# A change to a kernel

A Trainium2 kernel in Tile for eight cores. Each change is traced through the code before it is run; then its result is given, and at the end why.

## The inputs

From the reference program:

~~~python
kernel_name = 'mk_adj_resnorm_d2_adj_r2_4a912c'
~~~

The reference program's inputs, by name, type and shape, before any split over the cores:

~~~text
x: bfloat16 [5120, 64]
adj: bfloat16 [5120, 5120]
L0_gnn_W_u: bfloat16 [64, 64]
L0_gnn_diag_u: bfloat16 [2048]
L0_gnn_par_u: bfloat16 [2]
L0_gnn_W_i: bfloat16 [64, 64]
L0_gnn_diag_i: bfloat16 [3072]
L0_gnn_par_i: bfloat16 [2]
L0_gnn_ln_gamma: bfloat16 [64]
L0_gnn_ln_beta: bfloat16 [64]
L1_gnn_t: bfloat16 [1]
L1_gnn_B: bfloat16 [64, 64]
L1_gnn_W1: bfloat16 [65, 128]
L1_gnn_b1: bfloat16 [128]
L1_gnn_W2: bfloat16 [128, 64]
L1_gnn_b2: bfloat16 [64]
~~~

## The kernel

This version passes the check below.

~~~python
import concourse.bass as bass
import concourse.tile as tile
from concourse import mybir
from concourse.masks import make_identity
BF = mybir.dt.bfloat16
F32 = mybir.dt.float32
ALU = mybir.AluOpType
ACT = mybir.ActivationFunctionType
AX = mybir.AxisListType
N = 5120
D = 64
NC = 8
R = N // NC
P = 128
K = R // P
T = N // P
NU = 2048
TU = NU // P
E1 = D + 1
WARM = (5, 1, 0, 1, 2)
LEAD = 8
CHUNKS = (3,) + (2,) * 18 + (1,)
Q = T // NC
WARM_IN = (1, 1, 1, 1, 2)
FR = 4
def input_shard_spec():
    return {
        "adj": (("core_a", "core_b", "hbm"), None),
        "x": (("core_a", "core_b", "hbm"), None),
    }
ORDER = """
lt2 lo2 lt3 lo3 w0 lt4 lo4 w1 lt5 lo5 w2 lt6 lo6 w3 lt7 lo7 w4 z.0 z.8 zo0 zsend0 z.9 z.10 z.11 lt8 lo8 z.12
lt9 lo9 z.13 lt10 lo10 z.14 lt11 lo11 z.15 lt12 lo12 zo1 zsend1 z.16 lt13 lo13 z.17 lt14 lo14 z.18 lt15 lo15
z.19 lt16 lo16 z.20 lt17 lo17 z.21 lt18 lo18 z.22 lt19 lo19 z.23 lt20 lo20 zo2 zsend2 zr0 zg0 z.24 lt21 lo21
z.25 lt22 lo22 z.26 lt23 lo23 z.27 lt24 lo24 zr1 zg1 z.28 lt25 lo25 z.29 lt26 lo26 z.30 lt27 lo27 z.31 lt28
lo28 zo3 zsend3 z.32 lt29 lo29 z.33 lt30 lo30 z.34 lt31 lo31 z.35 lt32 lo32 zr2 zg2 z.36 lt33 lo33 z.37 lt34
lo34 z.38 lt35 lo35 z.39 lt36 lo36 lt38 zo4 lt37 lt39 lo38 zsend4 lo37 zr3 h00 h20 zr4 h10 zg3 h01 lo39 h11
zg4 h02 bt h03 bto h12 h04 hbias h13 sq0 hbo h14 r10 tg0 h21 tg1 h22 y0 sq1 h23 b0 r11 h24 a0 y1 h30 r20 sq2
b1 h31 n0 r12 h32 tg2 a1 f0 y2 h33 r21 fo0 h34 b2 n1 p0 h40 a2 sq3 po0 f1 h41 r13 bsend0 tg3 r22 h42 fo1 y3
h43 n2 p1 b3 h44 po1 a3 f2 s01 sq4 fo2 bsend1 r14 s00 tg4 r23 p2 s03 y4 hid0 n3 s04 b4 po2 s14 a4 bsend2 r24
s10 tanh f3 n4 s11 fo3 s02 lift p3 f4 s12 po3 fo4 s24 bsend3 th0 s20 drop1 p4 drop0 hid3 s22 po4 drop3 th3 in1
in0 in2 bsend4 s21 drop4 rsq drop2 s34 io0 s31 s30 gb1 gb2 in4 s41 gb0 in3 s44 b31 s40 io3 a31 s32 r31 b30 s42
n31 gb3 gb4 s13 a30 b32 xsend1 r30 s23 b34 a32 s33 a34 n30 r32 s43 r34 xsend0 n32 n34 xsend2 b33 xsend4 a33
r33 n33 xsend3
"""
ON_ACT = """
lo3 lo5 lo8 lo10 lo13 lo15 lo18 lo20 lo23 lo25 lo28 lo30 lo33 lo35 fo1 po1 lo37 lo38 zo0 zo1 zo2 zo3 zo4
""".split()
STORES = (1, 0, 4, 2, 3)
def kernel(tc, ins, outs):
    nc = tc.nc
    out = outs[0]
    x, adj = ins["x"], ins["adj"]
    groups = [list(range(NC))]
    q = tc.keep_in_program_order
    def bc(v, n):
        return v.unsqueeze(1).broadcast_to([P, n, D])
    with (
        tc.sbuf_pool(name="big", bufs=1) as big,
        tc.sbuf_pool(name="cst", bufs=1) as cst,
        tc.sbuf_pool(name="wk", bufs=1) as wk,
        tc.psum_pool(name="ps", bufs=1) as ps,
    ):
        bank = [ps.tile([P, 512], F32, name=f"bank{i}") for i in range(8)]
        dgr = cst.tile([T, P], BF, name="dgr")
        q(nc.gpsimd.dma_start(out=dgr[TU:T, :], in_=ins["L0_gnn_diag_i"][:].rearrange("(t p) -> t p", p=P)))
        q(nc.gpsimd.dma_start(out=dgr[0:TU, :], in_=ins["L0_gnn_diag_u"][:].rearrange("(t p) -> t p", p=P)))
        ident = cst.tile([P, P], BF, name="ident")
        make_identity(nc, ident[:])
        xx = cst.tile([P, K, 2, D], BF, name="xx")
        xo = xx[:, :, 0, :]
        w_sb = cst.tile([P, D], BF, name="w_sb")
        par = cst.tile([P, 2, 2], BF, name="par")
        a_sb = big.tile([P, K, N], BF, name="a_sb")
        vecs = cst.tile([P, 3, D], BF, name="vecs")
        b_sb = cst.tile([P, P], BF, name="b_sb")
        w1 = cst.tile([P, P], BF, name="w1")
        w1b = cst.tile([2, P], BF, name="w1b")
        tb = cst.tile([2, 1], BF, name="tb")
        w2 = cst.tile([P, D], BF, name="w2")
        a_view = adj[:, :].rearrange("(k p) c -> p k c", p=P)
        def load_a(i):
            lo, hi = sum(CHUNKS[:i]) * P, sum(CHUNKS[:i + 1]) * P
            q(nc.sync.dma_start(out=a_sb[:, :, lo:hi], in_=a_view[:, :, lo:hi]))
        q(nc.sync.dma_start(out=xo, in_=x[:, :].rearrange("(k p) f -> p k f", p=P)))
        load_a(0)
        q(nc.sync.dma_start(out=w_sb[0:D, :], in_=ins["L0_gnn_W_u"][:, :]))
        q(nc.sync.dma_start(out=w_sb[D:P, :], in_=ins["L0_gnn_W_i"][:, :]))
        for j, nm in enumerate(("L0_gnn_par_u", "L0_gnn_par_i")):
            q(nc.sync.dma_start(out=par[:, j, :], in_=ins[nm][:].unsqueeze(0).broadcast_to([P, 2])))
        small = [(vecs[:, j, :], ins[nm][:].unsqueeze(0).broadcast_to([P, D])) for j, nm in
                 enumerate(("L0_gnn_ln_gamma", "L0_gnn_ln_beta", "L1_gnn_b2"))]
        small += [(b_sb[0:D, 0:D], ins["L1_gnn_B"][:, :]), (w1[0:D, :], ins["L1_gnn_W1"][0:D, :]), (w2[:], ins["L1_gnn_W2"][:, :])]
        nc.scalar.preload_act_table(ACT.Abs_reciprocal_sqrt)
        zero = cst.tile([P, 512], BF, name="zero")
        q(nc.vector.memset(zero[:], 0.0))
        q(nc.vector.memset(b_sb[:], 0.0))
        q(nc.vector.memset(w1[:], 0.0))
        q(nc.vector.memset(tb[:], 1.0))
        side = cst.tile([P, T], F32, name="side")
        q(nc.vector.memset(side[:], 0.0))
        q(nc.vector.memset(side[0:D, 0:TU], 1.0))
        q(nc.vector.memset(side[D:P, TU:T], 1.0))
        cpar = cst.tile([P, T], F32, name="cpar")
        q(nc.vector.memset(cpar[:], 1.0))
        eps = cst.tile([P, 1], F32, name="eps")
        q(nc.vector.memset(eps[:], 1e-5))
        e_own = cst.tile([P, K, D], BF, name="e_own")
        at = big.tile([P, T, K, P], BF, name="at")
        zp_sb = [cst.tile([P, NC, D], BF, name=f"zp_sb{i}") for i in range(Q)]
        zr = [cst.tile([P, NC, D], BF, name=f"zr{i}") for i in range(Q)]
        zs = [cst.tile([P, D], BF, name=f"zs{i}") for i in range(Q)]
        zf = [cst.tile([P, NC, E1], BF, name=f"zf{i}") for i in range(Q)]
        for f in zf:
            q(nc.vector.memset(f[:, :, D:E1], 1.0))
        bT = cst.tile([P, D], BF, name="bT")
        x1 = cst.tile([P, K, P], BF, name="x1")
        q(nc.vector.memset(x1[:], 0.0))
        hb = cst.tile([P, 1], F32, name="hb")
        pid_v = nc.vector.partition_id()
        for i in range(1, len(CHUNKS)):
            load_a(i)
            if i >= 9 and small:
                dst, src = small.pop(0)
                q(nc.sync.dma_start(out=dst, in_=src))
        if True:
            zp = [bank[3 - i % 2][:].rearrange("p (r f) -> p r f", f=D) for i in range(Q)]
            pts = [b[:, 0:R // 2].bitcast(BF).rearrange("p (c r) -> p c r", r=P) for b in bank]
            def transpose_tile(t):
                pt = pts[4 + t % 4]
                for k in range(K):
                    q(nc.tensor.transpose(pt[:, k, :], a_sb[:, k, t * P:(t + 1) * P], ident[:]))
            def transpose_out(t, vector):
                pt = pts[4 + t % 4]
                if vector:
                    q(nc.vector.tensor_copy(at[:, t, :, :], pt))
                else:
                    q(nc.scalar.copy(at[:, t, :, :], pt))
            def z_tile(t):
                for k in range(K):
                    q(nc.tensor.matmul(zp[t // NC][:, t % NC, :], lhsT=a_sb[:, k, t * P:(t + 1) * P], rhs=e_own[:, k, :],
                                       start=(k == 0), stop=(k == K - 1)))
            def z_out(i):
                if f"zo{i}" in ON_ACT:
                    q(nc.scalar.copy(zp_sb[i][:], zp[i]))
                else:
                    q(nc.vector.tensor_copy(zp_sb[i][:], zp[i]))
            pw, pd = bank[0], bank[1]
            idle = pd[:]
            def warm(n):
                for _ in range(n):
                    q(nc.tensor.matmul(idle, lhsT=zero[:, 0:P], rhs=zero[:], start=True, stop=True))
            warm(WARM[0])
            psx = bank[2][:].bitcast(BF)
            xT = cst.tile([P, K, P], BF, name="xT")
            q(nc.vector.tensor_copy(xx[:, :, 1, :], xo))
            for k in range(K):
                q(nc.tensor.transpose(psx[:, k * P:(k + 1) * P], xx[:, k, :, :].rearrange("p j f -> p (j f)"), ident[:]))
            xs = cst.tile([P, K], F32, name="xs")
            q(nc.vector.tensor_reduce(xs[:], xo, axis=AX.X, op=ALU.add))
            xc = cst.tile([P, K, D], F32, name="xc")
            q(nc.vector.scalar_tensor_tensor(xc[:], xs[:].unsqueeze(2).broadcast_to([P, K, D]), -1.0 / D, xo,
                                             op0=ALU.mult, op1=ALU.add))
            q(nc.vector.tensor_tensor(xT[:], psx[:, 0:R].rearrange("f (k p) -> f k p", p=P),
                                      side[:, bass.ds(pid_v * K, K)].unsqueeze(2).broadcast_to([P, K, P]), op=ALU.mult))
            ws = cst.tile([P, 1], F32, name="ws")
            q(nc.vector.tensor_reduce(ws[:], w_sb[:], axis=AX.X, op=ALU.add))
            wc = cst.tile([P, D], BF, name="wc")
            q(nc.vector.scalar_tensor_tensor(wc[:], ws[:].broadcast_to([P, D]), -1.0 / D, w_sb[:], op0=ALU.mult, op1=ALU.add))
            parf = cst.tile([P, 2, 2], F32, name="parf")
            q(nc.gpsimd.tensor_copy(parf[:], par[:]))
            for j, (lo, hi) in enumerate(((0, TU), (TU, T))):
                q(nc.gpsimd.tensor_scalar(cpar[:, lo:hi], cpar[:, lo:hi], parf[:, j, 0:1], parf[:, j, 1:2], op0=ALU.mult, op1=ALU.mult))
            warm(WARM[1])
            for t in (0, 1):
                transpose_tile(t)
                transpose_out(t, False)
            psd = psx[:, R:R + T]
            q(nc.tensor.transpose(psd, dgr[:, :], ident[0:T, 0:T]))
            warm(WARM[2])
            for k in range(K):
                q(nc.tensor.matmul(pw[:, k * D:(k + 1) * D], lhsT=xT[:, k, :], rhs=wc[:], start=True, stop=True))
            dgc = cst.tile([P, K], F32, name="dgc")
            q(nc.vector.tensor_tensor(dgc[:], psd[:, bass.ds(pid_v * K, K)], cpar[:, bass.ds(pid_v * K, K)], op=ALU.mult))
            for k in range(K):
                q(nc.vector.scalar_tensor_tensor(e_own[:, k, :], pw[:, k * D:(k + 1) * D], dgc[:, k:k + 1], xc[:, k, :],
                                                 op0=ALU.mult, op1=ALU.add))
            q(nc.gpsimd.dma_start(out=w1b[0:1, :], in_=ins["L1_gnn_W1"][D:D + 1, :]))
            q(nc.gpsimd.dma_start(out=w1b[1:2, :], in_=ins["L1_gnn_b1"][:].unsqueeze(0)))
            q(nc.gpsimd.dma_start(out=tb[0:1, :], in_=ins["L1_gnn_t"][:].unsqueeze(0)))
            res2 = wk.tile([P, K, D], F32, name="res2")
            gam = wk.tile([P, E1], F32, name="gam")
            q(nc.gpsimd.memset(gam[:, D:E1], 1.0))
            q(nc.gpsimd.tensor_copy(gam[:, 0:D], vecs[:, 0, :]))
            q(nc.gpsimd.tensor_tensor(res2[:], xo, bc(vecs[:, 1, :], K), op=ALU.add))
            q(nc.gpsimd.tensor_tensor(res2[:], res2[:], xo, op=ALU.add))
        xg = [wk.tile([P, NC, D], BF, name=f"xg{k}") for k in range(K)]
        fin = [wk.tile([P // FR, NC, FR * D], BF, name=f"fin{k}") for k in range(K)]
        x1T = wk.tile([P, K, P], BF, name="x1T")
        xb = wk.tile([P, K, D], BF, name="xb")
        hg = wk.tile([P, K, E1], F32, name="hg")
        y = wk.tile([P, K, D], F32, name="y")
        st = wk.tile([P, K, 6], F32, name="st")
        mv = wk.tile([P, 3, K, 2], F32, name="mv")
        rs = wk.tile([P, 3, K], F32, name="rs")
        sq = wk.tile([P, K, D], F32, name="sq")
        base = wk.tile([P, K, D], BF, name="base")
        x1p = wk.tile([P, K, D], F32, name="x1p")
        nb = wk.tile([P, K, D], F32, name="nb")
        hT = wk.tile([P, K, P], BF, name="hT")
        x2 = wk.tile([P, K, D], BF, name="x2")
        cc = None
        if True:
            hb_ = [bank[i] for i in (0, 1, 2, 4, 3)]
            hs = [b[:, 0:E1] for b in hb_]
            gs = [b[:, 0:D] for b in hb_]
            def copy(name, dst, src):
                if name in ON_ACT:
                    q(nc.scalar.copy(dst, src))
                else:
                    q(nc.vector.tensor_copy(dst, src))
            def z_send(i):
                inc = cc.remote_dma_broadcast_einops(zr[i][:], zp_sb[i][:], remote_sem=cc.sems[i],
                                                     rearrange="R P S F -> S P R F")
                cc.wait_inc(cc.sems[i], inc, acquire=[zr[i][:]])
            def z_sum(i):
                with nc.allow_low_precision("A^T e is stored as bf16"):
                    q(nc.vector.tensor_reduce(zs[i][:], zr[i][:].rearrange("p r f -> p f r"), axis=AX.X, op=ALU.add))
            def z_gather(i):
                inc = cc.remote_dma_broadcast_einops(zf[i][:, :, 0:D], zs[i][:], remote_sem=cc.sems[Q + i],
                                                     repeat="R p f -> S p R f")
                cc.wait_inc(cc.sems[Q + i], inc, acquire=[zf[i][:, :, 0:D]])
            def h_part(k, i):
                for r in range(NC):
                    q(nc.tensor.matmul(hs[k], lhsT=at[:, i * NC + r, k, :], rhs=zf[i][:, r, :],
                                       start=(i == 0 and r == 0), stop=(i == Q - 1 and r == NC - 1)))
            def square(k):
                q(nc.scalar.activation(sq[:, k, :], hs[k][:, 0:D], ACT.Square, accum_out=mv[:, 0, k, 0:1]))
            def times_gamma(k):
                q(nc.vector.tensor_tensor(hg[:, k, :], hs[k], gam[:], op=ALU.mult))
            def rstd(j, k, var, scale):
                q(nc.scalar.activation(rs[:, j, k:k + 1], var, ACT.Abs_reciprocal_sqrt, bias=eps[:], scale=scale))
            def residual(k):
                q(nc.vector.scalar_tensor_tensor(y[:, k, :], hg[:, k, 0:D], rs[:, 0, k:k + 1], res2[:, k, :],
                                                 op0=ALU.mult, op1=ALU.add))
            def bn(k, src):
                q(nc.vector.bn_stats(out=st[:, k, :], in_=src))
            def bn2(j, k):
                q(nc.vector.bn_aggr(out=mv[:, j, k, :], in_=st[:, k, :]))
            def norm2(k):
                q(nc.vector.tensor_scalar(x1[:, k, 0:D], y[:, k, :], mv[:, 1, k, 0:1], rs[:, 1, k:k + 1],
                                          op0=ALU.subtract, op1=ALU.mult))
            flips = [bank[7][:, (k % 2) * D:(k % 2 + 1) * D].bitcast(BF) for k in range(K)]
            def flip_b():
                q(nc.tensor.transpose(bank[7][:, 3 * D:4 * D].bitcast(BF), b_sb[:], ident[:]))
            def flip_b_out():
                q(nc.vector.tensor_copy(bT[:], bank[7][:, 3 * D:4 * D].bitcast(BF)[:, 0:D]))
            def flip(k):
                q(nc.tensor.transpose(flips[k], x1[:, k, :], ident[:]))
            def flip_out(k):
                copy(f"fo{k}", x1T[:, k, :], flips[k])
            xm = [bank[6][:, k * D:(k + 1) * D] for k in range(K)]
            def proj(k):
                q(nc.tensor.matmul(xm[k], lhsT=x1T[:, k, :], rhs=bT[:], start=True, stop=True))
            def proj_out(k):
                copy(f"po{k}", xb[:, k, :], xm[k])
            def xb_send(k):
                inc = cc.remote_dma_broadcast_einops(xg[k][:], xb[:, k, :], remote_sem=cc.sems[k], repeat="R p f -> S p R f")
                cc.wait_inc(cc.sems[k], inc, acquire=[xg[k][:]])
            def spread(c, k):
                last = order.index(f"s{c}{k}") > order.index(f"gb{k}")
                for r in range(NC):
                    q(nc.tensor.matmul(gs[k], lhsT=at[:, r * K + c, k, :], rhs=xg[c][:, r, :],
                                       start=(c == 0 and r == 0), stop=(last and c == K - 1 and r == NC - 1)))
            def spread_base(k):
                last = order.index(f"gb{k}") > order.index(f"s{K - 1}{k}")
                q(nc.tensor.matmul(gs[k], lhsT=ident[:], rhs=base[:, k, :], start=False, stop=last))
            def z_first():
                for t in range(LEAD):
                    z_tile(t)
            hid = {0: bank[5][:, 0:3 * P], 3: bank[7][:, 2 * P:4 * P]}
            def hidden(lo, hi):
                q(nc.tensor.matmul(hid[lo], lhsT=w1[:], rhs=x1T[:, lo:hi, :].rearrange("f k p -> f (k p)"),
                                   start=True, stop=True))
            def hidden_out(lo, hi):
                q(nc.scalar.activation(hT[:, lo:hi, :].rearrange("h k p -> h (k p)"), hid[lo], ACT.Tanh, bias=hb[:]))
            def hidden_bias():
                q(nc.tensor.matmul(bank[7][:, 2 * D:2 * D + 1], lhsT=w1b[:], rhs=tb[:], start=True, stop=True))
            def hidden_bias_out():
                q(nc.vector.tensor_copy(hb[:], bank[7][:, 2 * D:2 * D + 1]))
            def table(f):
                q(nc.scalar.preload_act_table(f))
            pu = bank[5][:, 0:K * D]
            def lift():
                q(nc.gpsimd.tensor_tensor(x1p[:], x1[:, :, 0:D], bc(vecs[:, 2, :], K), op=ALU.add))
            def drop(k):
                q(nc.vector.scalar_tensor_tensor(nb[:, k, :], xb[:, k, :], hg[:, k, D:E1], x1p[:, k, :],
                                                 op0=ALU.mult, op1=ALU.subtract))
            def intra(k):
                q(nc.tensor.matmul(pu[:, k * D:(k + 1) * D], lhsT=hT[:, k, :], rhs=w2[:], start=True, stop=True))
            def intra_out(lo, hi):
                q(nc.vector.tensor_tensor(base[:, lo:hi, :].rearrange("p k f -> p (k f)"), pu[:, lo * D:hi * D],
                                          nb[:, lo:hi, :].rearrange("p k f -> p (k f)"), op=ALU.subtract))
            def norm3(k):
                q(nc.vector.tensor_scalar(x2[:, k, :], gs[k], mv[:, 2, k, 0:1], rs[:, 2, k:k + 1],
                                          op0=ALU.subtract, op1=ALU.mult))
            def x_send(k):
                inc = cc.remote_dma_broadcast_einops(fin[k][:], x2[:, k, :], remote_sem=cc.sems[K + k],
                                                     repeat="R (p i) f -> S p R (i f)", sizes={"i": FR})
                cc.wait_inc(cc.sems[K + k], inc, acquire=[fin[k][:]])
            steps = {"lift": (lift,), "bt": (flip_b,), "bto": (flip_b_out,), "hbias": (hidden_bias,), "hbo": (hidden_bias_out,), "tanh": (table, ACT.Tanh), "hid0": (hidden, 0, 3),
                     "hid3": (hidden, 3, 5), "th0": (hidden_out, 0, 3), "th3": (hidden_out, 3, 5),
                     "rsq": (table, ACT.Abs_reciprocal_sqrt), "io0": (intra_out, 0, 3), "io3": (intra_out, 3, 5)}
            for k in range(K):
                steps.update({
                    f"zsend{k}": (z_send, k), f"zr{k}": (z_sum, k), f"zg{k}": (z_gather, k), f"bsend{k}": (xb_send, k),
                    f"sq{k}": (square, k), f"tg{k}": (times_gamma, k),
                    f"r1{k}": (rstd, 0, k, mv[:, 0, k, 0:1], 1.0 / D), f"y{k}": (residual, k), f"b{k}": (bn, k, y[:, k, :]),
                    f"a{k}": (bn2, 1, k), f"r2{k}": (rstd, 1, k, mv[:, 1, k, 1:2], 1.0), f"n{k}": (norm2, k),
                    f"f{k}": (flip, k), f"fo{k}": (flip_out, k), f"p{k}": (proj, k), f"po{k}": (proj_out, k),
                    f"drop{k}": (drop, k), f"in{k}": (intra, k),
                    f"gb{k}": (spread_base, k),
                    f"b3{k}": (bn, k, gs[k]), f"a3{k}": (bn2, 2, k), f"r3{k}": (rstd, 2, k, mv[:, 2, k, 1:2], 1.0),
                    f"n3{k}": (norm3, k), f"xsend{k}": (x_send, k)})
                for c in range(K):
                    steps[f"s{c}{k}"] = (spread, c, k)
                    steps[f"h{k}{c}"] = (h_part, k, c)
            for i in range(Q):
                steps[f"zo{i}"] = (z_out, i)
            for t in range(T):
                if t >= LEAD:
                    steps[f"z.{t}"] = (z_tile, t)
                if t >= 2:
                    steps[f"lt{t}"] = (transpose_tile, t)
                    steps[f"lo{t}"] = (transpose_out, t, f"lo{t}" not in ON_ACT)
            steps["z.0"] = (z_first,)
            steps.update({f"w{i}": (warm, n) for i, n in enumerate(WARM_IN)})
            order = ORDER.split()
            assert sorted(order) == sorted(steps)
            cut = 1 + order.index(f"zg{Q - 1}")
            def run(part):
                for name in part:
                    steps[name][0](*steps[name][1:])
            with tc.collective(replica_groups=groups, shared_outs=[h[:] for h in zr + zf], sems=2 * Q) as cc:
                run(order[:cut])
            with tc.collective(replica_groups=groups, shared_outs=[g[:] for g in xg + fin], sems=2 * K) as cc:
                run(order[cut:])
        o_view = out[:, :].rearrange("(d k p i) f -> k p d (i f)", d=NC, k=K, i=FR)
        for i, k in enumerate(STORES):
            eng = nc.sync if i % 2 == 0 else nc.scalar
            eng.dma_start(out=o_view[k], in_=fin[k][:])
~~~

## The check

Each version is built for the chip and then run in the instruction-level simulator with its race detector on. The run must end, and the outputs must be finite and agree with the reference within bounds. A version can fail by a data race, a semaphore race, a deadlock, NaN or inf, wrong values, a read of memory that it has not written, or a refusal by the build. The simulator fills memory that was never written with NaN and refuses most reads of bytes that still belong to an earlier tile. Tile gives a tile its slot at its first write; tiles of one tag take their slots in the order in which the code first writes them, while other ready work may be reordered; a deadlock over slots is found when the kernel is built.

## Change 1, to the kernel above

~~~diff
--- before.py
+++ after.py
@@ -19,6 +19,7 @@
 E1 = D + 1
 WARM = (5, 1, 0, 1, 2)
 LEAD = 8
+RING = 7
 CHUNKS = (3,) + (2,) * 18 + (1,)
 Q = T // NC
 WARM_IN = (1, 1, 1, 1, 2)
@@ -29,19 +30,19 @@
         "x": (("core_a", "core_b", "hbm"), None),
     }
 ORDER = """
-lt2 lo2 lt3 lo3 w0 lt4 lo4 w1 lt5 lo5 w2 lt6 lo6 w3 lt7 lo7 w4 z.0 z.8 zo0 zsend0 z.9 z.10 z.11 lt8 lo8 z.12
-lt9 lo9 z.13 lt10 lo10 z.14 lt11 lo11 z.15 lt12 lo12 zo1 zsend1 z.16 lt13 lo13 z.17 lt14 lo14 z.18 lt15 lo15
-z.19 lt16 lo16 z.20 lt17 lo17 z.21 lt18 lo18 z.22 lt19 lo19 z.23 lt20 lo20 zo2 zsend2 zr0 zg0 z.24 lt21 lo21
-z.25 lt22 lo22 z.26 lt23 lo23 z.27 lt24 lo24 zr1 zg1 z.28 lt25 lo25 z.29 lt26 lo26 z.30 lt27 lo27 z.31 lt28
-lo28 zo3 zsend3 z.32 lt29 lo29 z.33 lt30 lo30 z.34 lt31 lo31 z.35 lt32 lo32 zr2 zg2 z.36 lt33 lo33 z.37 lt34
-lo34 z.38 lt35 lo35 z.39 lt36 lo36 lt38 zo4 lt37 lt39 lo38 zsend4 lo37 zr3 h00 h20 zr4 h10 zg3 h01 lo39 h11
-zg4 h02 bt h03 bto h12 h04 hbias h13 sq0 hbo h14 r10 tg0 h21 tg1 h22 y0 sq1 h23 b0 r11 h24 a0 y1 h30 r20 sq2
-b1 h31 n0 r12 h32 tg2 a1 f0 y2 h33 r21 fo0 h34 b2 n1 p0 h40 a2 sq3 po0 f1 h41 r13 bsend0 tg3 r22 h42 fo1 y3
-h43 n2 p1 b3 h44 po1 a3 f2 s01 sq4 fo2 bsend1 r14 s00 tg4 r23 p2 s03 y4 hid0 n3 s04 b4 po2 s14 a4 bsend2 r24
-s10 tanh f3 n4 s11 fo3 s02 lift p3 f4 s12 po3 fo4 s24 bsend3 th0 s20 drop1 p4 drop0 hid3 s22 po4 drop3 th3 in1
-in0 in2 bsend4 s21 drop4 rsq drop2 s34 io0 s31 s30 gb1 gb2 in4 s41 gb0 in3 s44 b31 s40 io3 a31 s32 r31 b30 s42
-n31 gb3 gb4 s13 a30 b32 xsend1 r30 s23 b34 a32 s33 a34 n30 r32 s43 r34 xsend0 n32 n34 xsend2 b33 xsend4 a33
-r33 n33 xsend3
+lt2 lo2 lt3 lo3 w0 lt4 lo4 w1 lt5 lo5 w2 lt6 lo6 w3 lt7 lo7 w4 z.0 a8. a9. z.8 zo0 zsend0 z.9 z.10 z.11 lt8
+lo8 a10. z.12 lt9 lo9 z.13 lt10 lo10 a11. z.14 lt11 lo11 z.15 lt12 lo12 a12. zo1 zsend1 z.16 lt13 lo13 z.17
+lt14 lo14 a13. zr0 zg0 z.18 lt15 lo15 z.19 lt16 lo16 a14. z.20 lt17 lo17 z.21 lt18 lo18 a15. z.22 lt19 lo19
+z.23 lt20 lo20 a16. zo2 zsend2 z.24 lt21 lo21 z.25 lt22 lo22 a17. zr1 zg1 z.26 lt23 lo23 z.27 lt24 lo24 a18.
+z.28 lt25 lo25 res z.29 lt26 lo26 a19. z.30 lt27 lo27 z.31 lt28 lo28 zo3 zsend3 z.32 lt29 lo29 z.33 lt30 lo30
+zr2 zg2 z.34 lt31 lo31 h00 z.35 lt32 lo32 h10 z.36 lt33 lo33 h20 z.37 lt34 lo34 z.38 lt35 lo35 z.39 lt36 lo36
+lt38 zo4 lt37 lt39 lo38 zsend4 lo37 zr3 zr4 zg3 h01 lo39 h11 zg4 h02 bt h03 bto h12 h04 hbias h13 sq0 hbo h14
+r10 tg0 h21 tg1 h22 y0 sq1 h23 b0 r11 h24 a0 y1 h30 r20 sq2 b1 h31 n0 r12 h32 tg2 a1 f0 y2 h33 r21 fo0 h34 b2
+n1 p0 h40 a2 sq3 po0 f1 h41 r13 bsend0 tg3 r22 h42 fo1 y3 h43 n2 p1 b3 h44 po1 a3 f2 s01 sq4 fo2 bsend1 r14
+s00 tg4 r23 p2 s03 y4 hid0 n3 s04 b4 po2 s14 a4 bsend2 r24 s10 tanh f3 n4 s11 fo3 s02 lift p3 f4 s12 po3 fo4
+s24 bsend3 th0 s20 drop1 p4 drop0 hid3 s22 po4 drop3 th3 in1 in0 in2 bsend4 s21 drop4 rsq drop2 s34 io0 s31
+s30 gb1 gb2 in4 s41 gb0 in3 s44 b31 s40 io3 a31 s32 r31 b30 s42 n31 gb3 gb4 s13 a30 b32 xsend1 r30 s23 b34 a32
+s33 a34 n30 r32 s43 r34 xsend0 n32 n34 xsend2 b33 xsend4 a33 r33 n33 xsend3
 """
 ON_ACT = """
 lo3 lo5 lo8 lo10 lo13 lo15 lo18 lo20 lo23 lo25 lo28 lo30 lo33 lo35 fo1 po1 lo37 lo38 zo0 zo1 zo2 zo3 zo4
@@ -71,7 +72,15 @@
         xo = xx[:, :, 0, :]
         w_sb = cst.tile([P, D], BF, name="w_sb")
         par = cst.tile([P, 2, 2], BF, name="par")
-        a_sb = big.tile([P, K, N], BF, name="a_sb")
+        a_first = big.tile([P, K, CHUNKS[0] * P], BF, name="a_first")
+        a_ring = [big.tile([P, K, 2 * P], BF, name=f"a_ring{i}") for i in range(RING)]
+        a_of, a_buf = [], []
+        for i, n in enumerate(CHUNKS):
+            a_of += [i] * n
+            a_buf.append(a_ring[(i - 1) % RING] if i else a_first)
+        def a_block(t, k):
+            j = t - sum(CHUNKS[:a_of[t]])
+            return a_buf[a_of[t]][:, k, j * P:(j + 1) * P]
         vecs = cst.tile([P, 3, D], BF, name="vecs")
         b_sb = cst.tile([P, P], BF, name="b_sb")
         w1 = cst.tile([P, P], BF, name="w1")
@@ -81,7 +90,7 @@
         a_view = adj[:, :].rearrange("(k p) c -> p k c", p=P)
         def load_a(i):
             lo, hi = sum(CHUNKS[:i]) * P, sum(CHUNKS[:i + 1]) * P
-            q(nc.sync.dma_start(out=a_sb[:, :, lo:hi], in_=a_view[:, :, lo:hi]))
+            q(nc.sync.dma_start(out=a_buf[i][:, :, 0:hi - lo], in_=a_view[:, :, lo:hi]))
         q(nc.sync.dma_start(out=xo, in_=x[:, :].rearrange("(k p) f -> p k f", p=P)))
         load_a(0)
         q(nc.sync.dma_start(out=w_sb[0:D, :], in_=ins["L0_gnn_W_u"][:, :]))
@@ -118,18 +127,20 @@
         q(nc.vector.memset(x1[:], 0.0))
         hb = cst.tile([P, 1], F32, name="hb")
         pid_v = nc.vector.partition_id()
-        for i in range(1, len(CHUNKS)):
+        def load_more(i):
             load_a(i)
             if i >= 9 and small:
                 dst, src = small.pop(0)
                 q(nc.sync.dma_start(out=dst, in_=src))
+        for i in range(1, RING + 1):
+            load_more(i)
         if True:
             zp = [bank[3 - i % 2][:].rearrange("p (r f) -> p r f", f=D) for i in range(Q)]
             pts = [b[:, 0:R // 2].bitcast(BF).rearrange("p (c r) -> p c r", r=P) for b in bank]
             def transpose_tile(t):
                 pt = pts[4 + t % 4]
                 for k in range(K):
-                    q(nc.tensor.transpose(pt[:, k, :], a_sb[:, k, t * P:(t + 1) * P], ident[:]))
+                    q(nc.tensor.transpose(pt[:, k, :], a_block(t, k), ident[:]))
             def transpose_out(t, vector):
                 pt = pts[4 + t % 4]
                 if vector:
@@ -138,7 +149,7 @@
                     q(nc.scalar.copy(at[:, t, :, :], pt))
             def z_tile(t):
                 for k in range(K):
-                    q(nc.tensor.matmul(zp[t // NC][:, t % NC, :], lhsT=a_sb[:, k, t * P:(t + 1) * P], rhs=e_own[:, k, :],
+                    q(nc.tensor.matmul(zp[t // NC][:, t % NC, :], lhsT=a_block(t, k), rhs=e_own[:, k, :],
                                        start=(k == 0), stop=(k == K - 1)))
             def z_out(i):
                 if f"zo{i}" in ON_ACT:
@@ -190,10 +201,6 @@
             q(nc.gpsimd.dma_start(out=tb[0:1, :], in_=ins["L1_gnn_t"][:].unsqueeze(0)))
             res2 = wk.tile([P, K, D], F32, name="res2")
             gam = wk.tile([P, E1], F32, name="gam")
-            q(nc.gpsimd.memset(gam[:, D:E1], 1.0))
-            q(nc.gpsimd.tensor_copy(gam[:, 0:D], vecs[:, 0, :]))
-            q(nc.gpsimd.tensor_tensor(res2[:], xo, bc(vecs[:, 1, :], K), op=ALU.add))
-            q(nc.gpsimd.tensor_tensor(res2[:], res2[:], xo, op=ALU.add))
         xg = [wk.tile([P, NC, D], BF, name=f"xg{k}") for k in range(K)]
         fin = [wk.tile([P // FR, NC, FR * D], BF, name=f"fin{k}") for k in range(K)]
         x1T = wk.tile([P, K, P], BF, name="x1T")
@@ -275,6 +282,11 @@
             def spread_base(k):
                 last = order.index(f"gb{k}") > order.index(f"s{K - 1}{k}")
                 q(nc.tensor.matmul(gs[k], lhsT=ident[:], rhs=base[:, k, :], start=False, stop=last))
+            def residuals():
+                q(nc.gpsimd.memset(gam[:, D:E1], 1.0))
+                q(nc.gpsimd.tensor_copy(gam[:, 0:D], vecs[:, 0, :]))
+                q(nc.gpsimd.tensor_tensor(res2[:], xo, bc(vecs[:, 1, :], K), op=ALU.add))
+                q(nc.gpsimd.tensor_tensor(res2[:], res2[:], xo, op=ALU.add))
             def z_first():
                 for t in range(LEAD):
                     z_tile(t)
@@ -333,6 +345,9 @@
                 if t >= 2:
                     steps[f"lt{t}"] = (transpose_tile, t)
                     steps[f"lo{t}"] = (transpose_out, t, f"lo{t}" not in ON_ACT)
+            for i in range(RING + 1, len(CHUNKS)):
+                steps[f"a{i}."] = (load_more, i)
+            steps["res"] = (residuals,)
             steps["z.0"] = (z_first,)
             steps.update({f"w{i}": (warm, n) for i, n in enumerate(WARM_IN)})
             order = ORDER.split()
~~~

### Trace

1. The diff, hunk by hunk.
 - `RING = 7` is added.
 - `ORDER` gains `a8.` to `a19.` and `res`. `zr0 zg0`, `zr1 zg1`, `zr2 zg2`, `h00`, `h10`, `h20` and `zr4` move.
 - `a_sb` becomes `a_first` (3 tiles wide) and seven `a_ring` tiles (2 tiles wide), reached through `a_of`, `a_buf` and `a_block`.
 - `load_a` writes `a_buf[i][:, :, 0:hi - lo]`.
 - Only chunks 1 to 7 are loaded up front. `load_more` also carries the `small` loads.
 - `transpose_tile` and `z_tile` read `a_block(t, k)`.
 - The four gpsimd lines for `gam` and `res2` move into `residuals`.
 - New step entries are added. Semaphore counts and `cut`'s formula stay the same.

2. Indexing. `CHUNKS` is 3, then eighteen 2s, then 1: 40 tiles in 20 chunks. Chunk 0 holds tiles 0–2, chunk i (1 to 18) holds tiles 2i+1 and 2i+2, and chunk 19 holds tile 39. For t=3, `a_of[3]` is 1, j = 3−3 = 0, and the buffer is `a_ring[0]`. For t=18, the chunk is 8, sum(CHUNKS[:8]) = 17, j = 1, and the buffer is `a_ring[(8-1) % 7]` = ring 0. For t=39, the chunk is 19, j = 0, and the buffer is ring 18%7 = 4; the load writes columns 0:128 only, and j=0 reads exactly those. For t=2, `a_first` is read at columns 256:384 of 384. All are in bounds, and each operand has the same [128,128] bf16 shape in SBUF as before.

3. Does any reload come, in program order, before the last read of the chunk it replaces? That would give wrong values with no race, because the dependency would be tracked the wrong way round. Reload i replaces chunk i−7, tiles 2i−13 and 2i−12.
 - `a8.` replaces tiles 3, 4: `lt3`, `lt4` and `z.0` (LEAD 8 covers z tiles 0–7) stand before it.
 - `a9.` replaces 5, 6: `lt6` and `z.0` stand before it.
 - `a10.` replaces 7, 8: `z.8 ... lt8 lo8 a10.` places both readers first.
 - `a11.` replaces 9, 10: z.9 and z.10 are earlier, `lt10 lo10 a11.`.
 - `a12.` replaces 11, 12: `lt12 lo12 a12.`, z.12 earlier.
 - `a13.` replaces 13, 14: `lt14 lo14 a13.`, z.14 earlier.
 - `a14.` replaces 15, 16: `lt16 lo16 a14.`, z.16 earlier.
 - `a15.` replaces 17, 18: `lt18 lo18 a15.`.
 - `a16.` replaces 19, 20: `lt20 lo20 a16.`.
 - `a17.` replaces 21, 22: `lt22 lo22 a17.`.
 - `a18.` replaces 23, 24: `lt24 lo24 a18.`.
 - `a19.` replaces 25, 26: `lt26 lo26 a19.`, z.26 earlier.
 Every reload follows its last readers.

4. Does each new chunk arrive before its first read in the text? z is the leading reader. Tile 17 (chunk 8) is first read at `z.17`, after `a8.`. Tile 27 (chunk 13) is read at `z.27`; `a13.` stands before z.18. Tile 37 (chunk 18) is read at `z.37`; `a18.` stands before z.28. Tile 39 is read at `z.39`; `a19.` stands before z.30. Chunks 1–7 reach tile 16 and are loaded before any step. No read sees the old contents.

5. Is the overwrite by DMA actually held back from PE reads? The ring buffers are whole tiles rewritten in place, with no second `tile()` call, so Tile records a WAR from the matmuls and transposes to the sync DMA, and a RAW from the DMA to later PE reads. These instructions are outside any critical section. The ring slots are separate tiles, so a reload touches only its own.

6. Can the sync queue lock up? `a8.` waits on PE through `z.0`. PE's `z.0` needs `e_own` and chunks 0–3, all from DMAs traced earlier. Each later reload waits only on work before it in the text, PE's reads among it, and each PE read waits only on work before it, its chunk's load included. Program order is a valid topological order, so no cycle forms on one core.

7. The `small` loads. `load_more` pops at i = 9..14, six pops for six entries, in ascending order: gamma at a9, beta at a10, b2 at a11, B at a12, W1 at a13, W2 at a14. Readers: `res` stands after `a18.`, so gamma and beta are written before `residuals` reads `vecs`; left in its old place, it would have read unwritten bytes. `lift` reads b2, `bt` reads `b_sb`, `hid0` reads `w1`, and `in1` reads `w2`, all much later. The zero memsets of `b_sb` and `w1` still precede their DMAs.

8. `residuals` itself. It writes `gam` and `res2` on gpsimd from SBUF operands only; the Trainium skill bars gpsimd from PSUM, and none is used. Outside `residuals`, the first reader of `gam` is `tg0`, and of `res2` is `y0`, both after `res`. The second add reads `res2` on the same partitions that each core wrote in the first, so the cross-core hazard does not arise, and Tile orders the pair anyway.

9. The moved `zr`/`zg`. `zr0` follows `zsend0`, and `zr1` follows `zsend1`; `zr2` follows `zsend2`; `zr3` and `zr4` follow `zsend3` and `zsend4`. Each uses its own `cc.sems[i]` or `cc.sems[Q + i]`, so no two of these sends and gathers share a semaphore. Across cores, could a vector engine stalled in `zr0` keep a peer waiting? `zr0` needs the peers' `zsend0`, which needs z.0 and `zo0` (on ACT), before it on every core. Later transposes' `lo` copies wait behind `zr0`, but no core's `zsend0` depends on them. `zg0` depends on `zr0`, which stands before it. No cycle.

10. The early `h00`, `h10`, `h20`. They write banks 0, 1 and 2, since `hb_` is banks (0, 1, 2, 4, 3). At that point z.32–z.39 write `zp[4]` = bank 3 - 4%2 = 3, and transposes use banks 4–7. Does h20 overwrite `zp[3]`, which is bank 2? `zo3` stands before z.32, and `h20` after z.35, so the bank was read out first and Tile orders the WAR. Bank 0's `pw` and bank 1's warm writes ended before. The groups opened with start at r=0 stay open until `h01`, `h11`, `h21`; no other matmul touches banks 0–2 between, so the has_written clearing that the Trainium skill's PSUM page warns of does not hit them.

11. Operands of `h00`: `at` tiles 0–7, written by `lo0`–`lo7`, and `zf[0]`, acquired by `zg0` with its ones column memset earlier. PE waits there for peers' `zg0`, which no peer gates behind its `h00`. `lo39` still follows `lt39` and precedes `bt` in bank 7. `zr4` ahead of `lo39` on vector waits for peers' `zsend4`, which needs `zo4` on ACT, not `lo39`.

12. The assert. `a8.`–`a19.` occur once each, their dot keeps them apart from `a0`..`a4` and `a30`..`a34`, and `res` occurs once; `range(RING + 1, 20)` gives the same twelve. Moved names appear once. `cut` still falls after `zg4`, before which all ten sends and gathers lie. Space shrinks: 51200 bytes per partition become 3840 + 17920.

13. Residual question: ordinary sync DMAs inside the `tc.collective` block. These are plain copies, not crossbar transposes, so the skill's transpose hazard does not apply; the body of `tc.collective` is not printed. The riskiest new access is a reload into a ring slot still being read, for instance `a10.` over tile 8; it is closed by `lt8 lo8 a10.` with z.8 earlier. No fault was found, so the forecast is a pass.

Verdict before the run: it passes the check (chance of passing: 88 in 100).

### Result

The version passed the check.

## Why change 1 passed

A near version read memory that it had not written, or went out of bounds:

~~~text
concourse.bass_interp.WorkerFailure: Worker process crashed during simulation: 1 (exit code 1), 2 (exit code 1), 3 (exit code 1), 4 (exit code 1), 5 (exit code 1), 6 (exit code 1), 7 (exit code 1), 8 (exit code 1)
Worker 1 raised RuntimeError: Attempt to read data for sbuf tensor vecs_133 (id: 19) accessed memory that's uninitialized
(The other workers' errors are in this exception's `raised`, and on stderr.)
~~~

From that version to this one:

~~~diff
--- before.py
+++ after.py
@@ -35,13 +35,13 @@
 lt14 lo14 a13. zr0 zg0 z.18 lt15 lo15 z.19 lt16 lo16 a14. z.20 lt17 lo17 z.21 lt18 lo18 a15. z.22 lt19 lo19
 z.23 lt20 lo20 a16. zo2 zsend2 z.24 lt21 lo21 z.25 lt22 lo22 a17. zr1 zg1 z.26 lt23 lo23 z.27 lt24 lo24 a18.
-z.28 lt25 lo25 z.29 lt26 lo26 a19. z.30 lt27 lo27 z.31 lt28 lo28 zo3 zsend3 z.32 lt29 lo29 z.33 lt30 lo30 zr2
-zg2 z.34 lt31 lo31 h00 z.35 lt32 lo32 h10 z.36 lt33 lo33 h20 z.37 lt34 lo34 h30 z.38 lt35 lo35 h40 z.39 lt36
-lo36 lt38 zo4 lt37 lt39 lo38 zsend4 lo37 zr3 zr4 zg3 h01 lo39 h11 zg4 h02 bt h03 bto h12 h04 hbias h13 sq0 hbo
-h14 r10 tg0 h21 tg1 h22 y0 sq1 h23 b0 r11 h24 a0 y1 r20 sq2 b1 h31 n0 r12 h32 tg2 a1 f0 y2 h33 r21 fo0 h34 b2
-n1 p0 a2 sq3 po0 f1 h41 r13 bsend0 tg3 r22 h42 fo1 y3 h43 n2 p1 b3 h44 po1 a3 f2 s01 sq4 fo2 bsend1 r14 s00
-tg4 r23 p2 s03 y4 hid0 n3 s04 b4 po2 s14 a4 bsend2 r24 s10 tanh f3 n4 s11 fo3 s02 lift p3 f4 s12 po3 fo4 s24
-bsend3 th0 s20 drop1 p4 drop0 hid3 s22 po4 drop3 th3 in1 in0 in2 bsend4 s21 drop4 rsq drop2 s34 io0 s31 s30
-gb1 gb2 in4 s41 gb0 in3 s44 b31 s40 io3 a31 s32 r31 b30 s42 n31 gb3 gb4 s13 a30 b32 xsend1 r30 s23 b34 a32 s33
-a34 n30 r32 s43 r34 xsend0 n32 n34 xsend2 b33 xsend4 a33 r33 n33 xsend3
+z.28 lt25 lo25 res z.29 lt26 lo26 a19. z.30 lt27 lo27 z.31 lt28 lo28 zo3 zsend3 z.32 lt29 lo29 z.33 lt30 lo30
+zr2 zg2 z.34 lt31 lo31 h00 z.35 lt32 lo32 h10 z.36 lt33 lo33 h20 z.37 lt34 lo34 z.38 lt35 lo35 z.39 lt36 lo36
+lt38 zo4 lt37 lt39 lo38 zsend4 lo37 zr3 zr4 zg3 h01 lo39 h11 zg4 h02 bt h03 bto h12 h04 hbias h13 sq0 hbo h14
+r10 tg0 h21 tg1 h22 y0 sq1 h23 b0 r11 h24 a0 y1 h30 r20 sq2 b1 h31 n0 r12 h32 tg2 a1 f0 y2 h33 r21 fo0 h34 b2
+n1 p0 h40 a2 sq3 po0 f1 h41 r13 bsend0 tg3 r22 h42 fo1 y3 h43 n2 p1 b3 h44 po1 a3 f2 s01 sq4 fo2 bsend1 r14
+s00 tg4 r23 p2 s03 y4 hid0 n3 s04 b4 po2 s14 a4 bsend2 r24 s10 tanh f3 n4 s11 fo3 s02 lift p3 f4 s12 po3 fo4
+s24 bsend3 th0 s20 drop1 p4 drop0 hid3 s22 po4 drop3 th3 in1 in0 in2 bsend4 s21 drop4 rsq drop2 s34 io0 s31
+s30 gb1 gb2 in4 s41 gb0 in3 s44 b31 s40 io3 a31 s32 r31 b30 s42 n31 gb3 gb4 s13 a30 b32 xsend1 r30 s23 b34 a32
+s33 a34 n30 r32 s43 r34 xsend0 n32 n34 xsend2 b33 xsend4 a33 r33 n33 xsend3
 """
 ON_ACT = """
@@ -202,8 +202,4 @@
             res2 = wk.tile([P, K, D], F32, name="res2")
             gam = wk.tile([P, E1], F32, name="gam")
-            q(nc.gpsimd.memset(gam[:, D:E1], 1.0))
-            q(nc.gpsimd.tensor_copy(gam[:, 0:D], vecs[:, 0, :]))
-            q(nc.gpsimd.tensor_tensor(res2[:], xo, bc(vecs[:, 1, :], K), op=ALU.add))
-            q(nc.gpsimd.tensor_tensor(res2[:], res2[:], xo, op=ALU.add))
         xg = [wk.tile([P, NC, D], BF, name=f"xg{k}") for k in range(K)]
         fin = [wk.tile([P // FR, NC, FR * D], BF, name=f"fin{k}") for k in range(K)]
@@ -287,4 +283,9 @@
                 last = order.index(f"gb{k}") > order.index(f"s{K - 1}{k}")
                 q(nc.tensor.matmul(gs[k], lhsT=ident[:], rhs=base[:, k, :], start=False, stop=last))
+            def residuals():
+                q(nc.gpsimd.memset(gam[:, D:E1], 1.0))
+                q(nc.gpsimd.tensor_copy(gam[:, 0:D], vecs[:, 0, :]))
+                q(nc.gpsimd.tensor_tensor(res2[:], xo, bc(vecs[:, 1, :], K), op=ALU.add))
+                q(nc.gpsimd.tensor_tensor(res2[:], res2[:], xo, op=ALU.add))
             def z_first():
                 for t in range(LEAD):
@@ -347,4 +348,5 @@
             for i in range(RING + 1, len(CHUNKS)):
                 steps[f"a{i}."] = (load_more, i)
+            steps["res"] = (residuals,)
             steps["z.0"] = (z_first,)
             steps.update({f"w{i}": (warm, n) for i, n in enumerate(WARM_IN)})
~~~

The place most likely to break was the deferred loading of `vecs`. Both versions load only chunks 0 to `RING` = 7 up front, and `load_more` pops from `small` only when `i >= 9`. So `vecs` receives gamma at `a9.`, beta at `a10.` and b2 at `a11.`, all inside `ORDER`.

In the near version `q(nc.gpsimd.tensor_copy(gam[:, 0:D], vecs[:, 0, :]))` and the `res2` add stood before the steps ran. They read `vecs` in program order ahead of its first write, so nothing could make them wait for it. The message names `vecs_133` as uninitialized; the instruction is not named, but the `gam` copy is likely, being the first such read.

The passing version moves the four lines into `residuals`, run by `res` after `a18.`. The reads now follow the gamma and beta DMAs, which Tile then orders as writes before reads. `tg0` and `y0`, the first readers of `gam` and `res2` outside `residuals`, come later still. The same diff also moves `h30` and `h40` later; they read `at` and `zf`, not `vecs`, so they do not bear on the message.

The rule, from the code and the message: a read traced before the first write of its bytes takes unwritten bytes.

The ring holds for the same reason in reverse: each reload follows both readers of the chunk it replaces, as in `lt8 lo8 a10.` with `z.8` earlier.

On a chip. No chip run of this version is shown, and a pass in the simulator leaves that open.

The trace in hindsight. Step 7 decided it: it placed the `vecs` pops and said of `residuals` that "left in its old place, it would have read unwritten bytes", which the near run shows. Step 9 holds: `zo0` reads `zp[0]`, tiles 0 to 7, and `z_first` covers those. Step 1 leaves out chunk 0, which `load_a(0)` also loads up front. Step 10 is wrong on where the groups end: they stay open until `h04`, `h14` and `h24`, which carry the stop; nothing else writes banks 0 to 2 before then, so its conclusion holds. The pass settles, for the simulator only, step 13's doubt about sync DMAs inside `tc.collective`, whose body is left out.

To carry over. When loads are deferred into a step list, check that every reader of anything those loads carry along, such as `small`, is also moved behind the step that issues them.
